# Layer 1: deeper condition ring, ELU intermediates folded into the weighted-sum tile, and a respread schedule for the next batch's prologue

A Trainium2 kernel in raw Bass, reviewed for correctness before it was run.

## The reference

~~~python
import numpy as np
import jax
import jax.numpy as jnp
def _softmax(x, axis=-1):
    return jax.nn.softmax(x, axis=axis)
def _gelu(x):
    return jax.nn.gelu(x, approximate=True)
def _silu(x):
    return jax.nn.silu(x)
def _sigmoid(x):
    return jax.nn.sigmoid(x)
def _layernorm(x, axis=-1, eps=1e-5):
    m = jnp.mean(x, axis=axis, keepdims=True)
    v = jnp.var(x, axis=axis, keepdims=True)
    return (x - m) / jnp.sqrt(v + eps)
def _scatter_add(tgt, idx, src, axis=0):
    return tgt.at[idx].add(src)
def _segment_sum(src, seg, n):
    return jax.ops.segment_sum(src, seg, n)
kernel_name = 'mk_adj_preln_d2_adj_256_83421f'
def setup_inputs(seed: int = 0):
    np.random.seed(seed)
    _w = jnp.asarray
    def _rec_inputs():
        import jax
        import jax.numpy as jnp
        _gk = jax.random.key(seed)
        x = -0.0005207 + 1.001 * jax.random.normal(jax.random.fold_in(_gk, 1), (8, 2048, 256), jnp.float32)
        _a = jax.random.bernoulli(jax.random.fold_in(_gk, 2), 0.015625, (2048, 2048))
        _a = jnp.logical_or(_a, jnp.swapaxes(_a, -1, -2))
        _a = jnp.logical_or(_a, jnp.eye(2048, dtype=bool))
        adj = _a.astype(jnp.int32)
        return x, adj
    x, adj = _rec_inputs()
    def _L0_gnn_setup():
        import jax, jax.numpy as jnp
        import numpy as np
        import math
        CHUNK = 256
        NUM_HEADS = 4
        EPS = 1e-05
        key = jax.random.key(seed)
        ks = jax.random.split(key, 12)
        B, N, F = (4, 2048, 256)
        x = jax.random.normal(ks[0], (B, N, F), dtype=jnp.float32)
        adj_matrix = jax.random.randint(ks[1], (N, N), 0, 2, dtype=jnp.int32)
        s = 1.0 / math.sqrt(F)
        Wq = jax.random.normal(ks[2], (F, F), dtype=jnp.float32) * s
        bq = jnp.zeros((F,), dtype=jnp.float32)
        Wk = jax.random.normal(ks[3], (F, F), dtype=jnp.float32) * s
        bk = jnp.zeros((F,), dtype=jnp.float32)
        Wv = jax.random.normal(ks[4], (F, F), dtype=jnp.float32) * s
        bv = jnp.zeros((F,), dtype=jnp.float32)
        Wo = jax.random.normal(ks[5], (F, F), dtype=jnp.float32) * s
        bo = jnp.zeros((F,), dtype=jnp.float32)
        gamma = jnp.ones((F,), dtype=jnp.float32)
        beta = jnp.zeros((F,), dtype=jnp.float32)
        return {'x': x, 'adj_matrix': adj_matrix, 'Wq': Wq, 'bq': bq, 'Wk': Wk, 'bk': bk, 'Wv': Wv, 'bv': bv, 'Wo': Wo, 'bo': bo, 'gamma': gamma, 'beta': beta}
    _L0_gnn_all = _L0_gnn_setup()
    _L0_gnn_in = {k: v for k, v in _L0_gnn_all.items() if k in ('Wq', 'bq', 'Wk', 'bk', 'Wv', 'bv', 'Wo', 'bo', 'gamma', 'beta', )}
    del _L0_gnn_all
    def _L1_gnn_setup():
        import jax, jax.numpy as jnp
        import numpy as np
        IN_DIM = 256
        OUT_DIM = 64
        NUM_HEADS = 4
        ALPHA = 0.2
        NEG_INF = -9000000000000000.0
        key = jax.random.key(seed)
        k1, k2, k3, k4 = jax.random.split(key, 4)
        B, N = (4, 2048)
        h = jax.random.normal(k1, (B, N, IN_DIM), dtype=jnp.float32)
        adj = jax.random.randint(k2, (N, N), 0, 2, dtype=jnp.int32)
        W = jax.random.normal(k3, (IN_DIM, NUM_HEADS * OUT_DIM), dtype=jnp.float32) * (1.0 / np.sqrt(IN_DIM))
        a = jax.random.normal(k4, (2 * OUT_DIM,), dtype=jnp.float32) * (1.0 / np.sqrt(2 * OUT_DIM))
        return {'h': h, 'adj': adj, 'W': W, 'a': a}
    _L1_gnn_all = _L1_gnn_setup()
    _L1_gnn_in = {k: v for k, v in _L1_gnn_all.items() if k in ('W', 'a', )}
    del _L1_gnn_all
    return {
        "x": x,
        "adj": adj,
        "L0_gnn_Wq": _L0_gnn_in["Wq"],
        "L0_gnn_bq": _L0_gnn_in["bq"],
        "L0_gnn_Wk": _L0_gnn_in["Wk"],
        "L0_gnn_bk": _L0_gnn_in["bk"],
        "L0_gnn_Wv": _L0_gnn_in["Wv"],
        "L0_gnn_bv": _L0_gnn_in["bv"],
        "L0_gnn_Wo": _L0_gnn_in["Wo"],
        "L0_gnn_bo": _L0_gnn_in["bo"],
        "L0_gnn_gamma": _L0_gnn_in["gamma"],
        "L0_gnn_beta": _L0_gnn_in["beta"],
        "L1_gnn_W": _L1_gnn_in["W"],
        "L1_gnn_a": _L1_gnn_in["a"],
    }
def reference(x, adj, L0_gnn_Wq, L0_gnn_bq, L0_gnn_Wk, L0_gnn_bk, L0_gnn_Wv, L0_gnn_bv, L0_gnn_Wo, L0_gnn_bo, L0_gnn_gamma, L0_gnn_beta, L1_gnn_W, L1_gnn_a):
    import jax
    import jax.numpy as jnp
    def _L0_gnn_ref(x, adj_matrix, Wq, bq, Wk, bk, Wv, bv, Wo, bo, gamma, beta):
        import jax, jax.numpy as jnp
        import numpy as np
        import math
        CHUNK = 256
        NUM_HEADS = 4
        EPS = 1e-05
        B, N, Fin = x.shape
        H = NUM_HEADS
        Dout = Wq.shape[0]
        Dh = Dout // H
        Nc = N // CHUNK
        q = (x @ Wq.T + bq).reshape(B, N, H, Dh).transpose(0, 2, 1, 3)
        k = (x @ Wk.T + bk).reshape(B, N, H, Dh).transpose(0, 2, 1, 3)
        v = (x @ Wv.T + bv).reshape(B, N, H, Dh).transpose(0, 2, 1, 3)
        kc = k.reshape(B, H, Nc, CHUNK, Dh)
        vc = v.reshape(B, H, Nc, CHUNK, Dh)
        scores = jnp.einsum('bhnd,bhjcd->bhnjc', q, kc) / jnp.sqrt(jnp.asarray(Dh, dtype=q.dtype))
        scores = jnp.clip(scores, -10.0, 10.0)
        mask = adj_matrix.reshape(N, Nc, CHUNK)[None, None]
        scores = jnp.where(mask == 0, jnp.asarray(-10.0, scores.dtype), scores)
        attn = jax.nn.softmax(scores, axis=-1)
        ctx = jnp.einsum('bhnjc,bhjcd->bhnd', attn, vc)
        ctx = ctx.transpose(0, 2, 1, 3).reshape(B, N, Dout)
        out = ctx @ Wo.T + bo
        out = out + x
        mu = jnp.mean(out, axis=-1, keepdims=True)
        var = jnp.mean(jnp.square(out - mu), axis=-1, keepdims=True)
        out = (out - mu) * jax.lax.rsqrt(var + EPS) * gamma + beta
        return out
    def _L1_gnn_ref(h, adj, W, a):
        import jax, jax.numpy as jnp
        import numpy as np
        IN_DIM = 256
        OUT_DIM = 64
        NUM_HEADS = 4
        ALPHA = 0.2
        NEG_INF = -9000000000000000.0
        B, N, _ = h.shape
        H, D = (NUM_HEADS, OUT_DIM)
        q = (h @ W).reshape(B, N, H, D)
        a_src, a_dst = (a[:D], a[D:])
        e_src = jnp.einsum('bnhd,d->bnh', q, a_src)
        e_dst = jnp.einsum('bnhd,d->bnh', q, a_dst)
        e = e_src[:, :, None, :] + e_dst[:, None, :, :]
        e = jnp.where(e >= 0, e, ALPHA * e)
        mask = (adj > 0)[None, :, :, None]
        e = jnp.where(mask, e, NEG_INF)
        attn = jax.nn.softmax(e, axis=2)
        h_prime = jnp.einsum('bijh,bjhd->bihd', attn, q)
        return jax.nn.elu(h_prime.reshape(B, N, H * D))
    h = jnp.maximum(_layernorm(x, axis=-1), 0.0)
    x = x + _L0_gnn_ref(h, adj, L0_gnn_Wq, L0_gnn_bq, L0_gnn_Wk, L0_gnn_bk, L0_gnn_Wv, L0_gnn_bv, L0_gnn_Wo, L0_gnn_bo, L0_gnn_gamma, L0_gnn_beta)
    h = jnp.maximum(_layernorm(x, axis=-1), 0.0)
    x = x + _L1_gnn_ref(h, adj, L1_gnn_W, L1_gnn_a)
    return x
_drawn_inputs = setup_inputs
def setup_inputs(seed=0):
    import zlib
    import numpy as np
    out = dict(_drawn_inputs(seed))
    spreads = {'L0_gnn_bq': (0.0, 0.8),
     'L0_gnn_bk': (0.0, 0.8),
     'L0_gnn_bv': (0.0, 0.1),
     'L0_gnn_bo': (0.0, 0.401),
     'L0_gnn_gamma': (1.0, 0.2),
     'L0_gnn_beta': (0.0, 0.1)}
    factors = {'L1_gnn_a': 4.396}
    for name, (base, spread) in spreads.items():
        noise = np.random.default_rng([zlib.crc32(name.encode()), seed]).standard_normal(out[name].shape)
        drawn = base * np.exp(spread * noise) if base else spread * noise
        out[name] = jnp.asarray(drawn.astype(out[name].dtype))
    for name, factor in factors.items():
        out[name] = (out[name] * factor).astype(out[name].dtype)
    return out
~~~

## The kernel before

This version passed the check below.

Parts that the change does not touch are left out, as marked.

~~~python
import math
from contextlib import ExitStack
import concourse.bass as bass
from concourse import mybir
ALU = mybir.AluOpType
ACT = mybir.ActivationFunctionType
AX = mybir.AxisListType
F32 = mybir.dt.float32
F32R = mybir.dt.float32r
F16 = mybir.dt.float16
I32 = mybir.dt.int32
U8 = mybir.dt.uint8
RMAX = bass.bass_isa.ReduceOp.max
P = 128
B, N, F = 8, 2048, 256
H, D = 4, 64
E1 = D + 1
CHUNK = 256
NC = N // CHUNK
JC = CHUNK // P
NT = N // P
STRIP = 512
NS = N // STRIP
IT = STRIP // P
KC = F // P
STEPS = NC * H
EPS = 1e-5
CLIP = 10.0
SCALE = 1.0 / math.sqrt(D)
P_LOW = math.exp(-2 * CLIP)
LIFT = 10.0 * math.log(2.0)
# ... lines 32 to 39 left out
def mask_block(nc, adj, ident16, mask8, mask_dram):
    with ExitStack() as ctx:
        sb = lambda name, shape, dt: ctx.enter_context(nc.sbuf_tensor(name, shape, dt))
        sem = lambda name: ctx.enter_context(nc.semaphore(name))
        adj_in = sb("adj_in", [P, 2, N], I32)
        adj16 = sb("adj16", [P, 2, N], F16)
        adj_t = [ctx.enter_context(nc.psum_tensor(f"adj_t{k}", [P, NT, P], F16)) for k in range(2)]
# ... lines 47 to 96 left out
T_USES, K_USES, V_USES = NT // 2, NS * H // 2, NT // 2
Q_USES = H // 2
PROLOGUE_USES = T_USES + K_USES + V_USES + Q_USES
STRIP_USES = STEPS + Q_USES + 2
W_AT = 2
BATCH_USES = PROLOGUE_USES + NS * STRIP_USES - Q_USES
SLOTS = 3
assert BATCH_USES % SLOTS == 0 and STRIP_USES % SLOTS == 0
STRIP_ACTS = Q_USES + STEPS
BATCH_ACTS = K_USES + NS * STRIP_ACTS
PROBS = 4
LAG = 2
OUTS = 2
def layer0_block(nc, x, wq_t, bq, wk_t, bk, wv_t, bv, wo_t, bo, gamma, beta, x1, mask8):
    with ExitStack() as ctx:
        sb = lambda name, shape, dt=F32: ctx.enter_context(nc.sbuf_tensor(name, shape, dt))
        ps = lambda name, shape, dt=F32: ctx.enter_context(nc.psum_tensor(name, shape, dt))
        sem = lambda name: ctx.enter_context(nc.semaphore(name))
# ... lines 115 to 190 left out
        Y_CHAIN = 7
# ... lines 192 to 219 left out
        def _(pool):
# ... lines 221 to 232 left out
            with pool.Fori(0, B) as b:
                pool.wait_ge(moments_done, b + 1)
                nc.gpsimd.tensor_tensor(rstd[:, :], moments[:, :, 1], eps_s[:, :], ALU.add).then_inc(var_eps_done, 1)
                pool.wait_ge(var_eps_done, b + 1)
                nc.gpsimd.tensor_tensor(rstd[:, :], rstd[:, :], neg_half[:, :], ALU.pow).then_inc(rstd_done, 1)
                for k in range(T_USES):
                    pool.wait_ge(slot_filled, b * BATCH_USES + t_use(k) + 1)
                    pool_gate(nc, pool_cell)
                    pair = hs[:, 2 * k:2 * k + 2, :]
                    nc.gpsimd.tensor_scalar(pair, pair, 0.0, None, ALU.max).then_inc(h_relu_done, 1)
                    pool.wait_ge(h_relu_done, b * T_USES + k + 1)
                    nc.gpsimd.tensor_tensor(pair, pair, bo_s[:, :].unsqueeze(1).to_broadcast([P, 2, F]),
                                            ALU.add).then_inc(h_res_done, 1)
                with pool.Fori(0, NS) as s:
                    g = b * NS + s
                    for c in range(1, NC):
                        for h in range(H):
# ... lines 250 to 253 left out
                            nc.gpsimd.tensor_tensor(ctx_sum[:, :, h, :], ctx_sum[:, :, h, :], ctx_part[:, h, :, :],
                                                    ALU.add).then_inc(ctx_added, 1)
                    pool.wait_ge(y_moments_done, g + 1)
                    across = lambda v: v.unsqueeze(2).to_broadcast([P, IT, F])
# ... lines 258 to 273 left out
        def _(pe):
# ... lines 275 to 280 left out
            with pe.Fori(0, B) as b:
# ... lines 282 to 321 left out
                def turn(s, use, slot):
# ... lines 323 to 329 left out
                    last.then_inc(slot_filled, 1)
                def project(turned, use, slot):
                    fill(use)
                    freed(turned)
# ... lines 334 to 389 left out
        def _(act):
            act.wait_ge(consts_ready, 2)
            act.wait_ge(consts_loaded, 16 * len(consts))
            with act.Fori(0, B) as b:
# ... lines 394 to 404 left out
                def make_bound(strip, c, clipped):
                    act.wait_ge(slot_free, clipped + 1 + SLOTS)
                    nc.scalar.activation(bound[:, c % 2, :, :], mask8[:, c * JC:(c + 1) * JC, bass.ds(strip * STRIP, STRIP)],
                                         ACT.Identity, bias=low[:, 0:1]).then_inc(bound_ready, 1)
                def queries(qu, use, slot):
                    act.wait_ge(slot_filled, use + 1)
# ... lines 411 to 414 left out
                def strip_body(s, has_before, has_next):
                    us = u0 + strip_base(s)
                    for i in range(STEPS):
# ... lines 418 to 420 left out
                        nc.scalar.activation(slot[:, :, :], slot[:, :, :], ACT.Exp,
                                             bias=shift[:, 0:1], scale=SCALE).then_inc(act_done, 1)
                        c, h = divmod(i, H)
                        if h == 1 and 2 <= c + 1 < NC:
# ... lines 425 to 440 left out
        def _(dve):
# ... lines 442 to 445 left out
            with dve.Fori(0, B) as b:
# ... lines 447 to 464 left out
                for k in range(T_USES):
                    dve.wait_ge(slot_filled, u0 + t_use(k) + 1)
                    nc.vector.tensor_scalar(h_t[:, :, 2 * k * P:(2 * k + 2) * P], slots[t_use(k) % SLOTS][:, :, 0:2 * P],
                                            0.0, None, ALU.max).then_inc(slot_free, 1)
                for s in range(NS):
                    for hp in range(H // 2):
# ... lines 471 to 492 left out
                def queries(qu, acted, slot):
                    dve.wait_ge(act_done, acted)
                    for r in range(2):
                        h = 2 * qu + r
                        last = nc.vector.scalar_tensor_tensor(q_lo[:, h, :], slot[:, r, :],
                                                              bq_s[:, h:h + 1], q_hi[:, h, :].bitcast(F32),
                                                              ALU.add, ALU.subtract)
                    last.then_inc(slot_free, 1)
                def close(s, use, slot):
# ... lines 502 to 505 left out
                    nc.vector.tensor_tensor(y[:, :, :].rearrange("p t f -> p (t f)"),
                                            slot[:, :, :].rearrange("p r n -> p (r n)"),
                                            hs[:, bass.ds(s * IT, IT), :].rearrange("p t f -> p (t f)"),
                                            ALU.add).then_inc(slot_free, 1)
                def close_statistics(s, use):
                    g = b * NS + s
# ... lines 512 to 520 left out
                def strip_body(s, has_before, has_next):
# ... lines 522 to 525 left out
                    def clip(i):
# ... lines 527 to 530 left out
                        nc.vector.scalar_tensor_tensor(probs[:, i % PROBS, :, :], slot_at(s, at(i, has_before))[:, :, :],
                                                             P_LOW, bound[:, (i // H) % 2, :, :], ALU.max, ALU.min)\
                            .then_inc(slot_free, 1)
                    def invert(i):
# ... lines 535 to 564 left out
                    else:
                        copy_turned(us + end, slot_at(s, end))
                        close(s, us + end + 1, slot_at(s, end + 1))
                        close_statistics(s, us + end + 1)
                for qu in range(Q_USES):
                    queries(qu, a0 + K_USES + qu + 1, slot_at(0, qu - Q_USES))
                strip_body(0, False, True)
                with dve.Fori(1, NS - 1) as s:
                    strip_body(s, True, True)
                strip_body(NS - 1, True, False)
BF16 = mybir.dt.bfloat16
WIDE = F + 2 * H
HALF = N // 2
HT = HALF // P
HALVES = 2
UNITS = H * HALVES
BSTEPS = UNITS * NT
RING = 4
CONDS = 2
PRO = 2
T_PAIRS = IT // 2
STRIP_PRO = T_PAIRS + IT + 1
BATCH_PRO = NS * STRIP_PRO
PLAIN = 4
MIXED = 6
PAIRS = NT // 2
SUM_W = 2 * E1
PER_BANK = 3
BANKS = -(-HT // PER_BANK)
SIGN_SCALE = 2.0 ** 80
SD_ROWS = IT * 2 * H
def layer1_block(nc, x1, w, a, out, mask_dram, s_dram, d_dram):
    with ExitStack() as ctx:
        sb = lambda name, shape, dt=F32: ctx.enter_context(nc.sbuf_tensor(name, shape, dt))
        ps = lambda name, shape, dt=F32: ctx.enter_context(nc.psum_tensor(name, shape, dt))
        sem = lambda name: ctx.enter_context(nc.semaphore(name))
        mask16 = sb("mask16", [P, NT, N], F16)
# ... lines 602 to 610 left out
        eps1 = sb("eps1", [P, IT])
        neg_one = sb("neg_one", [P, 1])
        dve_cell = sb("dve_cell1", [P, 1])
        xs = sb("x1_s", [P, 2, IT, F])
# ... lines 615 to 626 left out
        d_rel = sb("d_rel", [P, NT, H])
        b_big = sb("b_big", [P, NT, H])
        b_small = sb("b_small", [P, NT, H])
        a_next = sb("a_next", [P, NT, 2, H])
        a_now = sb("a_now", [P, NT, 2, H])
        d_sign = sb("d_sign", [P, NT, H])
        sign = sb("sign", [P, NT, H])
        x32 = sb("x32", [P, NT, 2, E1])
        x_plain = sb("x_plain", [P, H, PAIRS, PLAIN, E1], F16)
        x_mixed = sb("x_mixed", [P, H, PAIRS, MIXED, E1], F16)
        s_all = sb("s_all", [P, 2, N])
        cond = sb("cond", [P, CONDS, HALF], BF16)
        u = sb("u", [P, RING, HALF], F16)
        u2 = sb("u2", [P, RING // 2, HALF], F16)
        den = sb("den", [P, HT, 2])
        rc = sb("rc", [P, HT])
        rate = sb("rate", [P, HT * 2])
        t = sb("t", [P, HT * 2, D])
        v1 = sb("v1", [P, HT, D])
        e = sb("e", [P, HT, D])
        o_s = sb("o_s", [P, NT, F])
        sums = [ps(f"sums{k}", [P, BANKS, STRIP]) for k in range(HALVES)]
        pro = [ps(f"pro{k}", [P, STRIP]) for k in range(PRO)]
        consts_loaded = sem("w_loaded")
        consts_ready = sem("consts1_ready")
        w_chain = sem("w_chain")
        w_ready = sem("w_ready")
        ones_ready = sem("ones_ready")
        mask_loaded = sem("mask_loaded")
        x_loaded = [sem("x1_loaded0"), sem("x1_loaded1")]
        stats_done = sem("stats1_done")
        moments_done = sem("moments1_done")
        var_eps_done = sem("var_eps1_done")
        rstd_done = sem("rstd1_done")
        norm_done = sem("norm1_done")
        pro_filled = sem("pro_filled")
        pro_free = sem("pro_free")
        s_stored = [sem("s_stored0"), sem("s_stored1")]
# ... lines 665 to 686 left out
        v1_done = sem("v1_done")
        elu_done = sem("elu_done")
        b_signed = sem("b_signed")
        x_part_done = sem("x_part_done")
        e_done = sem("e_done")
        res_loaded = [sem("res_loaded0"), sem("res_loaded1")]
        out_ready = sem("out_ready")
        out_stored = [sem("out_stored0"), sem("out_stored1")]
        consts = [(w_s[:, :, 0:F], w.rearrange("(c p) o -> p c o", p=P)),
# ... lines 696 to 710 left out
        def _(sp):
# ... lines 712 to 717 left out
            def store_s(pb, k):
                sp.wait_ge(pro_free, pro_freed(s_use(pb, k)))
                for t in range(IT):
                    first = k * STRIP + t * P
                    sp.dma_start(s_dram[pb][:, first:first + P], sd_rows[t * 2 * H:t * 2 * H + H, k % 2, :])\
                        .then_inc(s_stored[k % 2], 16)
            def load_s(b, h, guard):
# ... lines 725 to 739 left out
            def store_out(b, half):
                sp.wait_ge(out_ready, b * UNITS + UNITS - HALVES + half + 1)
                tiles = slice(half * HT, (half + 1) * HT)
                sp.dma_start(rows(out[b])[:, tiles, :], o_s[:, tiles, :]).then_inc(out_stored[half], 16)
# ... lines 744 to 751 left out
            for half in range(HALVES):
                load_res(0, half, False)
            def batch(b, first, last):
                for m in range(UNITS):
                    if m in (0, 2, 4):
# ... lines 757 to 777 left out
        def _(pool):
# ... lines 779 to 790 left out
            def inverse_std(pb, k):
                pool.wait_ge(moments_done, pb * NS + k + 1)
                nc.gpsimd.tensor_tensor(rstd[:, :], moments[:, :, 1], eps1[:, :], ALU.add).then_inc(var_eps_done, 1)
                pool.wait_ge(var_eps_done, pb * NS + k + 1)
                nc.gpsimd.tensor_tensor(rstd[:, :], rstd[:, :], neg_half1[:, :], ALU.pow).then_inc(rstd_done, 1)
# ... lines 796 to 801 left out
        def _(pe):
# ... lines 803 to 808 left out
            def transposes(pb, k, pair):
# ... lines 810 to 816 left out
                last.then_inc(pro_filled, 1)
            def project(pb, k, t):
                if t % 2 == 0:
                    pe.wait_ge(pro_free, pro_freed(t_use(pb, k, t // 2)))
# ... lines 821 to 831 left out
            def step(b, m, j):
# ... lines 833 to 841 left out
                else:
                    pe.wait_ge(u_made, RING + n + 1)
                for t in range(HT):
                    group = sums[m % HALVES][:, t // PER_BANK, (t % PER_BANK) * SUM_W:(t % PER_BANK + 1) * SUM_W]
                    cols = slice(t * P, (t + 1) * P)
                    ends = j == NT - 1 and (t % PER_BANK == PER_BANK - 1 or t == HT - 1)
                    if j % 2 == 0:
                        for part in range(PLAIN):
                            side = part // 2
                            left = u[:, j % RING, cols] if side == 0 else u2[:, j // 2 % 2, cols]
                            last = nc.tensor.matmul(group[:, side * E1:(side + 1) * E1], left, x_plain[:, h, j // 2, part, :],
                                                    start=(j == 0 and t % PER_BANK == 0 and part == 0), stop=False,
                                                    skip_group_check=True)
                    else:
                        for part in range(2):
                            nc.tensor.matmul(group[:, :], u[:, j % RING, cols],
                                             x_mixed[:, h, j // 2, 2 * part:2 * part + 2, :].rearrange("p k e -> p (k e)"),
                                             start=False, stop=False, skip_group_check=True)
                        for part in range(2):
                            last = nc.tensor.matmul(group[:, E1:SUM_W], mask16[:, j, i0 + t * P:i0 + (t + 1) * P],
                                                    x_mixed[:, h, j // 2, 4 + part, :],
                                                    start=False, stop=(ends and part == 1), skip_group_check=True)
                last.then_inc(u_used, 1)
            for k in range(NS):
                for pair in range(T_PAIRS):
                    transposes(0, k, pair)
                for t in range(IT):
                    project(0, k, t)
                turn_s(0, k)
            def batch(b, last):
                for m in range(UNITS):
                    k = m - 1
                    begins = 0 <= k < NS and not last
                    ends = 0 <= k - 1 < NS and not last
                    for j in range(NT):
                        step(b, m, j)
                        if ends and j == 0:
                            project(b + 1, k - 1, 2)
                        if ends and j == 3:
                            project(b + 1, k - 1, 3)
                        if ends and j == 7:
                            turn_s(b + 1, k - 1)
                        if begins and j == 8:
                            transposes(b + 1, k, 0)
                        if begins and j == 11:
                            transposes(b + 1, k, 1)
                        if begins and j == 12:
                            project(b + 1, k, 0)
                        if begins and j == 15:
                            project(b + 1, k, 1)
            with pe.Fori(0, B - 1) as b:
                batch(b, False)
            batch(B - 1, True)
        @block.scalar
        def _(act):
            act.wait_ge(consts_ready, 2)
            def relu_t(pb, k, pair):
                act.wait_ge(pro_filled, t_use(pb, k, pair) + 1)
                nc.scalar.activation(h_t[:, :, pair * 2 * P:(pair + 1) * 2 * P],
                                     bank(k, pair)[:, :].rearrange("p (c n) -> p c n", c=KC), ACT.Relu).then_inc(pro_free, 1)
            def keep_q(pb, k, t):
                if k == 0 and t == 0 and not (isinstance(pb, int) and pb == 0):
                    act.wait_ge(x_mul_done, pb * H)
                act.wait_ge(pro_filled, q_use(pb, k, t) + 1)
                tile = k * IT + t
                acc = bank(k, T_PAIRS + t)
                nc.scalar.activation(q_s[:, tile, :].rearrange("p (h e) -> p h e", e=E1)[:, :, 0:D],
                                     acc[:, 0:F].rearrange("p (h d) -> p h d", d=D), ACT.Copy)
                nc.scalar.activation(sd[:, tile, :, :].rearrange("p s h -> p (s h)"), acc[:, F:WIDE], ACT.Copy).then_inc(pro_free, 1)
            def keep_s(pb, k):
                if not (isinstance(pb, int) and pb == 0 and k < 2):
                    act.wait_ge(s_stored[k % 2], (pb * (NS // 2) + k // 2) * IT * 16)
                act.wait_ge(pro_filled, s_use(pb, k) + 1)
                nc.scalar.activation(sd_rows[:, k % 2, :], bank(k, T_PAIRS + IT)[0:SD_ROWS, 0:P], ACT.Copy).then_inc(pro_free, 1)
            def weights(pb):
                act.wait_ge(z_parts_done, pb + 1)
                if not (isinstance(pb, int) and pb == 0):
                    act.wait_ge(x_mul_done, pb * H)
                nc.scalar.activation(b_big[:, :, :], d_rel[:, :, :], ACT.Exp, bias=lift[:, 0:1])
                nc.scalar.activation(b_small[:, :, :], d_rel[:, :, :], ACT.Exp, bias=lift[:, 0:1], scale=0.2)
                nc.scalar.activation(a_next[:, :, 0, :], z_neg[:, :, :], ACT.Exp, bias=zero[:, 0:1], scale=0.8)
                nc.scalar.activation(a_next[:, :, 1, :], z_pos[:, :, :], ACT.Exp, bias=zero[:, 0:1], scale=-0.8)\
                    .then_inc(ab_done, 1)
            def high(pb, h, guard):
                act.wait_ge(x_mul_done, pb * H + h + 1)
                if guard:
                    act.wait_ge(u_used, RING + (pb - 1) * BSTEPS + (h + 1) * HALVES * NT)
                nc.scalar.activation(x_plain[:, h, :, 0:PLAIN:2, :], x32[:, 0:NT:2, :, :], ACT.Copy)
                nc.scalar.activation(x_mixed[:, h, :, 0:2, :], x32[:, 1:NT:2, :, :], ACT.Copy).then_inc(x_high_done, 1)
            def signs(b, first):
                if not first:
                    act.wait_ge(cond_ready, b * BSTEPS)
                act.wait_ge(pro_free, pro_freed(q_use(b, NS - 1, IT - 1)))
                nc.scalar.activation(d_sign[:, :, :], sd[:, :, 1, :], ACT.Copy, scale=SIGN_SCALE)\
                    .then_inc(d_sign_done, 1)
            def take_a(b):
                act.wait_ge(ab_done, b + 1)
                nc.scalar.activation(a_now[:, :, :, :], a_next[:, :, :, :], ACT.Copy).then_inc(a_now_done, 1)
            def compare(b, m, j):
                h = m // HALVES
                n = step_of(b, m, j)
                if m % HALVES == 0 and j == 0:
                    act.wait_ge(s_loaded[h % 2], (b * (H // 2) + h // 2 + 1) * 16)
                    if h == 0:
                        act.wait_ge(d_sign_done, b + 1)
                act.wait_ge(u_made, n + 1 + RING - CONDS)
                first = (m % HALVES) * HALF
                nc.scalar.activation(cond[:, j % CONDS, :],
                                     s_all[:, h % 2, first:first + HALF],
                                     ACT.Relu, bias=d_sign[:, j, h:h + 1], scale=SIGN_SCALE).then_inc(cond_ready, 1)
            def exponent(b, m):
                f = b * UNITS + m
                act.wait_ge(v1_done, f + 1)
                nc.scalar.activation(e[:, :, :], v1[:, :, :], ACT.Exp, bias=neg_one[:, 0:1]).then_inc(e_done, 1)
            act.wait_ge(ones_ready, 2)
            for k in range(NS):
                for pair in range(T_PAIRS):
                    relu_t(0, k, pair)
                for t in range(IT):
                    keep_q(0, k, t)
                keep_s(0, k)
            weights(0)
            high(0, 0, False)
            high(0, 1, False)
            def batch(b, first, last):
                signs(b, first)
                for m in range(UNITS):
                    prev = (b, m - 1) if m else (b - 1, UNITS - 1)
                    has_prev = m > 0 or not first
                    k = m - 1
                    begins = 0 <= k < NS and not last
                    ends = 0 <= k - 1 < NS and not last
                    for j in range(NT):
                        compare(b, m, j)
                        if ends and j == 0:
                            keep_q(b + 1, k - 1, 0)
                        if ends and j == 3:
                            keep_q(b + 1, k - 1, 1)
                        if j == 14 and m >= 6 and not last:
                            high(b + 1, m - 6, True)
                        if j == 14 and m < 2:
                            high(b, m + 2, not first)
                        if ends and j == 4:
                            keep_q(b + 1, k - 1, 2)
                        if j == 5 and m == 6 and not last:
                            weights(b + 1)
                        if ends and j == 7:
                            keep_q(b + 1, k - 1, 3)
                        if ends and j == 11:
                            keep_s(b + 1, k - 1)
                        if begins and j == 12:
                            relu_t(b + 1, k, 0)
                        if begins and j == 15:
                            relu_t(b + 1, k, 1)
                        if j == 14 and has_prev:
                            exponent(*prev)
                        if j == 15 and m == 0:
                            take_a(b)
            batch(0, True, False)
            with act.Fori(1, B - 1) as b:
                batch(b, False, False)
            batch(B - 1, False, True)
            exponent(B - 1, UNITS - 1)
        @block.vector
        def _(dve):
            dve.sem_inc(u_made, RING)
            dve.sem_inc(evicted, HALVES)
            dve.wait_ge(consts_ready, 1)
            nc.vector.memset(q_s[:, :, :], 1.0).then_inc(ones_ready, 2)
            dve.wait_ge(consts_loaded, 16 * len(consts))
            for c in range(KC):
                if c:
# ... lines 1014 to 1019 left out
                for k in range(2):
                    last = nc.vector.tensor_reduce(w_s[:, c, F + k * H:F + (k + 1) * H], wa[:, k, :, :], AX.X, ALU.add)
                last.then_inc(*((w_chain, 1) if c < KC - 1 else (w_ready, 1)))
            def statistics(pb, k):
# ... lines 1024 to 1039 left out
            def top_of_tiles(pb):
                dve.wait_ge(pro_free, pro_freed(q_use(pb, NS - 1, IT - 1)))
                if not (isinstance(pb, int) and pb == 0):
                    dve.wait_ge(d_max_stored, pb * 16)
                nc.vector.tensor_reduce(d_max[:, :], sd[:, :, 1, :].rearrange("p t h -> p h t"), AX.X, ALU.max)\
                    .then_inc(d_max_done, 1)
            def top_of_all(pb):
                dve.wait_ge(d_all_loaded, (pb + 1) * 16)
                nc.vector.tensor_reduce(d_top[:, :], d_all.rearrange("p (q h) -> p h q", h=H), AX.X, ALU.max)\
                    .then_inc(d_top_done, 1)
            def relative(pb):
                dve.wait_ge(d_top_done, pb + 1)
                if not (isinstance(pb, int) and pb == 0):
                    dve.wait_ge(ab_done, pb)
                top = d_top[:, :].unsqueeze(1).to_broadcast([P, NT, H])
                nc.vector.tensor_tensor(z[:, :, :], sd[:, :, 0, :], top, ALU.add)
                nc.vector.tensor_tensor(d_rel[:, :, :], sd[:, :, 1, :], top, ALU.subtract).then_inc(zd_done, 1)
            def split_z(pb):
                dve.wait_ge(zd_done, pb + 1)
                nc.vector.tensor_scalar(z_neg[:, :, :], z[:, :, :], 0.0, None, ALU.min)
                nc.vector.tensor_scalar(z_pos[:, :, :], z[:, :, :], 0.0, None, ALU.max).then_inc(z_parts_done, 1)
            def sign_b(pb):
                dve.wait_ge(ab_done, pb + 1)
                nc.vector.tensor_tensor(b_small[:, :, :], b_small[:, :, :], sign[:, :, :], ALU.mult).then_inc(b_signed, 1)
            def weigh(pb, h, side):
                if side == 0:
                    if not (isinstance(pb, int) and pb == 0 and h == 0):
                        dve.wait_ge(x_part_done, 2 * (pb * H + h))
                    dve.wait_ge(b_signed, pb + 1)
# ... lines 1069 to 1085 left out
            def pick(b, m, j):
                n = step_of(b, m, j)
                first = (m % HALVES) * HALF
                dve.wait_ge(cond_ready, n + 1)
                dve.wait_ge(u_used, n + 1)
                nc.vector.tensor_tensor(u[:, j % RING, :], cond[:, j % CONDS, :], mask16[:, j, first:first + HALF],
                                        ALU.min).then_inc(u_made, 1)
            def rest(b, m, j):
                n = step_of(b, m, j)
                first = (m % HALVES) * HALF
                dve.wait_ge(u_made, RING + n + 1)
                nc.vector.tensor_tensor(u2[:, j // 2 % 2, :], mask16[:, j, first:first + HALF], u[:, j % RING, :],
                                        ALU.subtract).then_inc(u2_ready, 1)
            def banks(m):
                acc = sums[m % HALVES]
                full = (BANKS - 1) * PER_BANK
                wide = acc[:, 0:BANKS - 1, 0:PER_BANK * SUM_W].rearrange("p k (q c) -> p k q c", c=E1)
                rest_ = acc[:, BANKS - 1, 0:(HT - full) * SUM_W].rearrange("p (q c) -> p q c", c=E1)
                return 2 * full, wide, rest_
            def den_parts(b, m):
                dve.wait_ge(u_used, RING + step_of(b, m, NT - 1) + 1)
                dve.wait_ge(a_now_done, b + 1)
                n, wide, rest_ = banks(m)
                first = (m % HALVES) * HT
                rates = a_now[:, first:first + HT, :, m // HALVES]
                flat = den[:, :, :].rearrange("p q s -> p (q s)")
                nc.vector.tensor_tensor(flat[:, 0:n].rearrange("p (k q) -> p k q", k=BANKS - 1), wide[:, :, :, D],
                                        rates[:, 0:n // 2, :].rearrange("p (k q) s -> p k q s", k=BANKS - 1)
                                        .rearrange("p k q s -> p k (q s)"), ALU.mult)
                nc.vector.tensor_tensor(flat[:, n:2 * HT], rest_[:, :, D], rates[:, n // 2:HT, :].rearrange("p q s -> p (q s)"),
                                        ALU.mult).then_inc(den_parts_done, 1)
            def den_sum(b, m):
                dve.wait_ge(den_parts_done, b * UNITS + m + 1)
                nc.vector.tensor_tensor(den[:, :, 0], den[:, :, 0], den[:, :, 1], ALU.add).then_inc(den_done, 1)
            def invert(b, m):
                dve.wait_ge(den_done, b * UNITS + m + 1)
                nc.vector.reciprocal(rc[:, :], den[:, :, 0]).then_inc(rc_done, 1)
            def rates_of(b, m):
                dve.wait_ge(rc_done, b * UNITS + m + 1)
                first = (m % HALVES) * HT
                nc.vector.tensor_tensor(rate[:, :].rearrange("p (q s) -> p q s", s=2), a_now[:, first:first + HT, :, m // HALVES],
                                        rc[:, :].unsqueeze(2).to_broadcast([P, HT, 2]), ALU.mult).then_inc(rate_done, 1)
            def weighted(b, m):
                dve.wait_ge(rate_done, b * UNITS + m + 1)
                n, wide, rest_ = banks(m)
                nc.vector.tensor_tensor(t[:, 0:n, :].rearrange("p (k q) d -> p k q d", k=BANKS - 1), wide[:, :, :, 0:D],
                                        rate[:, 0:n].rearrange("p (k q) -> p k q", k=BANKS - 1).unsqueeze(3)
                                        .to_broadcast([P, BANKS - 1, n // (BANKS - 1), D]), ALU.mult)
                nc.vector.tensor_tensor(t[:, n:2 * HT, :], rest_[:, :, 0:D],
                                        rate[:, n:2 * HT].unsqueeze(2).to_broadcast([P, 2 * HT - n, D]),
                                        ALU.mult).then_inc(evicted, 1)
            def value_plus_one(b, m):
                f = b * UNITS + m
                dve.wait_ge(evicted, HALVES + f + 1)
                nc.vector.scalar_tensor_tensor(v1[:, :, :], t[:, 0:2 * HT:2, :], 1.0, t[:, 1:2 * HT:2, :], ALU.add, ALU.add)\
                    .then_inc(v1_done, 1)
            def elu(b, m):
                f = b * UNITS + m
                dve.wait_ge(e_done, f + 1)
                nc.vector.scalar_tensor_tensor(e[:, :, :], e[:, :, :], 1.0, v1[:, :, :], ALU.min, ALU.max).then_inc(elu_done, 1)
            def finish(b, m):
                f = b * UNITS + m
                half, h = m % HALVES, m // HALVES
                slab = o_s[:, half * HT:(half + 1) * HT, h * D:(h + 1) * D]
                dve.wait_ge(elu_done, f + 1)
                dve.wait_ge(res_loaded[half], (b + 1) * 16)
                nc.vector.scalar_tensor_tensor(slab, e[:, :, :], -1.0, slab, ALU.add, ALU.add).then_inc(out_ready, 1)
            for k in range(NS):
                statistics(0, k)
                aggregate(0, k)
                normalize(0, k)
            top_of_tiles(0)
            top_of_all(0)
            relative(0)
            split_z(0)
            sign_b(0)
            for h in range(2):
                weigh(0, h, 0)
                weigh(0, h, 1)
                low(0, h, 0)
                low(0, h, 1)
                back(0, h)
            dve.wait_ge(mask_loaded, 16)
            def batch(b, first, last):
                for m in range(UNITS):
                    prev = (b, m - 1) if m else (b - 1, UNITS - 1)
                    has_prev = m > 0 or not first
                    k = m - 1
                    side_work = 0 <= k < NS and not last
                    for j in range(NT):
                        pick(b, m, j)
# ... lines 1177 to 1185 left out
                        if has_prev:
                            if j == 4:
                                den_parts(*prev)
                            if j == 5:
                                den_sum(*prev)
                            if j == 6:
                                invert(*prev)
                            if j == 7:
                                rates_of(*prev)
                            if j == 8:
                                weighted(*prev)
                            if j == 9:
                                value_plus_one(*prev)
                            if j == 14:
                                elu(*prev)
                            if j == 15:
                                finish(*prev)
                        if not last:
                            if m == 5 and j == 9:
                                top_of_tiles(b + 1)
                            if m == 5 and j == 15:
                                top_of_all(b + 1)
                            if m == 6 and j == 0:
                                relative(b + 1)
                            if m == 6 and j == 1:
                                split_z(b + 1)
                            if m == 6 and j == 8:
                                sign_b(b + 1)
                        built = (b + 1, m - 6) if m >= 6 and not last else (b, m + 2) if m < 2 else None
                        if built and j in (10, 11):
                            weigh(*built, j - 10)
                        closed = (b + 1, 0) if m == 7 and not last else (b, m + 1) if 0 <= m < 3 and not (m == 0 and first) else None
                        if closed and j in (2, 3):
                            low(*closed, j - 2)
                        if closed and j == 4:
                            back(*closed)
            batch(0, True, False)
            with dve.Fori(1, B - 1) as b:
                batch(b, False, False)
            batch(B - 1, False, True)
            for closing in (den_parts, den_sum, invert, rates_of, weighted, value_plus_one, elu, finish):
                closing(B - 1, UNITS - 1)
_INS = ["x", "adj", "L0_gnn_Wq", "L0_gnn_bq", "L0_gnn_Wk", "L0_gnn_bk", "L0_gnn_Wv", "L0_gnn_bv",
        "L0_gnn_Wo", "L0_gnn_bo", "L0_gnn_gamma", "L0_gnn_beta", "L1_gnn_W", "L1_gnn_a"]
def build(nc, x, adj, wq_t, bq, wk_t, bk, wv_t, bv, wo_t, bo, gamma, beta, w, a, out):
    x1 = nc.dram_tensor("x1", [B, N, F], F32).ap()
    mask_dram = nc.dram_tensor("mask_t", [P, NT, N], U8).ap()
    s_dram = nc.dram_tensor("s_turned", [B, H, N], F32).ap()
    d_dram = nc.dram_tensor("d_tops", [B, P, H], F32).ap()
    with nc.sbuf_tensor("mask8", [P, NT, N], U8) as mask8:
        with nc.sbuf_tensor("ident16", [P, P], F16) as ident16:
# ... lines 1237 to 1239 left out
def kernel(**inputs):
# ... lines 1241 to 1245 left out
    for name in _INS:
# ... lines 1247 to 1251 left out
        args.append(nc.dram_tensor(f"in_{name}", a.shape, mybir.dt.from_np(a.dtype), kind="ExternalInput").ap())
    args.append(nc.dram_tensor("out", [B, N, F], F32, kind="ExternalOutput").ap())
# ... lines 1254 to 1257 left out
~~~

## The change

The change lets ScalarE run up to four compare steps ahead of VectorE by raising `CONDS` from 2 to 4. The 4 KiB per partition this costs is recovered by making `v1` and `e` the even and odd slabs of `t`, with the ELU chain computed in place. The next batch's `turn_s`, projections, evacuations and weight building move to other steps of the unit, so that each consumer comes well after its producer and the engines stall less.

~~~diff
--- before.py
+++ after.py
@@ -579,9 +579,9 @@
 HALVES = 2
 UNITS = H * HALVES
 BSTEPS = UNITS * NT
 RING = 4
-CONDS = 2
+CONDS = 4
 PRO = 2
 T_PAIRS = IT // 2
 STRIP_PRO = T_PAIRS + IT + 1
 BATCH_PRO = NS * STRIP_PRO
@@ -641,10 +641,10 @@
         den = sb("den", [P, HT, 2])
         rc = sb("rc", [P, HT])
         rate = sb("rate", [P, HT * 2])
         t = sb("t", [P, HT * 2, D])
-        v1 = sb("v1", [P, HT, D])
-        e = sb("e", [P, HT, D])
+        v1 = t[:, 0:2 * HT:2, :]
+        e = t[:, 1:2 * HT:2, :]
         o_s = sb("o_s", [P, NT, F])
         sums = [ps(f"sums{k}", [P, BANKS, STRIP]) for k in range(HALVES)]
         pro = [ps(f"pro{k}", [P, STRIP]) for k in range(PRO)]
         consts_loaded = sem("w_loaded")
@@ -874,22 +874,22 @@
                     begins = 0 <= k < NS and not last
                     ends = 0 <= k - 1 < NS and not last
                     for j in range(NT):
                         step(b, m, j)
-                        if ends and j == 0:
+                        if ends and j == 1:
+                            project(b + 1, k - 1, 1)
+                        if ends and j == 2:
                             project(b + 1, k - 1, 2)
-                        if ends and j == 3:
+                        if ends and j == 5:
                             project(b + 1, k - 1, 3)
-                        if ends and j == 7:
+                        if ends and j == 9:
                             turn_s(b + 1, k - 1)
                         if begins and j == 8:
                             transposes(b + 1, k, 0)
                         if begins and j == 11:
                             transposes(b + 1, k, 1)
-                        if begins and j == 12:
+                        if begins and j == 14:
                             project(b + 1, k, 0)
-                        if begins and j == 15:
-                            project(b + 1, k, 1)
             with pe.Fori(0, B - 1) as b:
                 batch(b, False)
             batch(B - 1, True)
         @block.scalar
@@ -951,9 +951,9 @@
                                      ACT.Relu, bias=d_sign[:, j, h:h + 1], scale=SIGN_SCALE).then_inc(cond_ready, 1)
             def exponent(b, m):
                 f = b * UNITS + m
                 act.wait_ge(v1_done, f + 1)
-                nc.scalar.activation(e[:, :, :], v1[:, :, :], ACT.Exp, bias=neg_one[:, 0:1]).then_inc(e_done, 1)
+                nc.scalar.activation(e, v1, ACT.Exp, bias=neg_one[:, 0:1]).then_inc(e_done, 1)
             act.wait_ge(ones_ready, 2)
             for k in range(NS):
                 for pair in range(T_PAIRS):
                     relu_t(0, k, pair)
@@ -972,28 +972,28 @@
                     begins = 0 <= k < NS and not last
                     ends = 0 <= k - 1 < NS and not last
                     for j in range(NT):
                         compare(b, m, j)
-                        if ends and j == 0:
+                        if ends and j == 1:
+                            relu_t(b + 1, k - 1, 1)
+                        if ends and j == 4:
                             keep_q(b + 1, k - 1, 0)
-                        if ends and j == 3:
+                        if j == 15 and m >= 6 and not last:
+                            high(b + 1, m - 6, True)
+                        if j == 15 and m < 2:
+                            high(b, m + 2, not first)
+                        if ends and j == 7:
                             keep_q(b + 1, k - 1, 1)
-                        if j == 14 and m >= 6 and not last:
-                            high(b + 1, m - 6, True)
-                        if j == 14 and m < 2:
-                            high(b, m + 2, not first)
-                        if ends and j == 4:
+                        if j == 7 and m == 6 and not last:
+                            weights(b + 1)
+                        if ends and j == 8:
                             keep_q(b + 1, k - 1, 2)
-                        if j == 5 and m == 6 and not last:
-                            weights(b + 1)
-                        if ends and j == 7:
+                        if ends and j == 11:
                             keep_q(b + 1, k - 1, 3)
-                        if ends and j == 11:
+                        if ends and j == 15:
                             keep_s(b + 1, k - 1)
-                        if begins and j == 12:
+                        if begins and j == 14:
                             relu_t(b + 1, k, 0)
-                        if begins and j == 15:
-                            relu_t(b + 1, k, 1)
                         if j == 14 and has_prev:
                             exponent(*prev)
                         if j == 15 and m == 0:
                             take_a(b)
@@ -1136,21 +1136,21 @@
                                         ALU.mult).then_inc(evicted, 1)
             def value_plus_one(b, m):
                 f = b * UNITS + m
                 dve.wait_ge(evicted, HALVES + f + 1)
-                nc.vector.scalar_tensor_tensor(v1[:, :, :], t[:, 0:2 * HT:2, :], 1.0, t[:, 1:2 * HT:2, :], ALU.add, ALU.add)\
+                nc.vector.scalar_tensor_tensor(v1, v1, 1.0, e, ALU.add, ALU.add)\
                     .then_inc(v1_done, 1)
             def elu(b, m):
                 f = b * UNITS + m
                 dve.wait_ge(e_done, f + 1)
-                nc.vector.scalar_tensor_tensor(e[:, :, :], e[:, :, :], 1.0, v1[:, :, :], ALU.min, ALU.max).then_inc(elu_done, 1)
+                nc.vector.scalar_tensor_tensor(e, e, 1.0, v1, ALU.min, ALU.max).then_inc(elu_done, 1)
             def finish(b, m):
                 f = b * UNITS + m
                 half, h = m % HALVES, m // HALVES
                 slab = o_s[:, half * HT:(half + 1) * HT, h * D:(h + 1) * D]
                 dve.wait_ge(elu_done, f + 1)
                 dve.wait_ge(res_loaded[half], (b + 1) * 16)
-                nc.vector.scalar_tensor_tensor(slab, e[:, :, :], -1.0, slab, ALU.add, ALU.add).then_inc(out_ready, 1)
+                nc.vector.scalar_tensor_tensor(slab, e, -1.0, slab, ALU.add, ALU.add).then_inc(out_ready, 1)
             for k in range(NS):
                 statistics(0, k)
                 aggregate(0, k)
                 normalize(0, k)
@@ -1200,21 +1200,21 @@
                                 elu(*prev)
                             if j == 15:
                                 finish(*prev)
                         if not last:
-                            if m == 5 and j == 9:
+                            if m == 5 and j == 10:
                                 top_of_tiles(b + 1)
-                            if m == 5 and j == 15:
+                            if m == 6 and j == 0:
                                 top_of_all(b + 1)
-                            if m == 6 and j == 0:
+                            if m == 6 and j == 1:
                                 relative(b + 1)
-                            if m == 6 and j == 1:
+                            if m == 6 and j == 2:
                                 split_z(b + 1)
                             if m == 6 and j == 8:
                                 sign_b(b + 1)
                         built = (b + 1, m - 6) if m >= 6 and not last else (b, m + 2) if m < 2 else None
-                        if built and j in (10, 11):
-                            weigh(*built, j - 10)
+                        if built and j in (9, 10):
+                            weigh(*built, j - 9)
                         closed = (b + 1, 0) if m == 7 and not last else (b, m + 1) if 0 <= m < 3 and not (m == 0 and first) else None
                         if closed and j in (2, 3):
                             low(*closed, j - 2)
                         if closed and j == 4:
~~~

## The check

The check is the build for the chip, then a run in the instruction-level simulator with its race detector on. The run must end, and the outputs must be finite and agree with the reference within bounds. The ways it can end:

A. it passes
B. a data race: two accesses to the same memory (SBUF, PSUM or DRAM) that nothing orders, a PSUM bank conflict among them
C. a semaphore race: a wait that different increments can meet, or an increment or clear that is not ordered with a wait and can change what the wait sees
D. deadlock or hang: instructions wait on each other for ever, whether the build finds the cycle, the simulator stops, or the run times out
E. NaN or inf turns up in an output or on the way
F. wrong values: finite, but they differ from the reference by more than the check allows
G. a read of memory that was never written or still holds another tile's data, or an access out of bounds
H. the build refuses the kernel: no space, an operand or instruction that the hardware rules do not allow, or a check of the builder such as low-precision accumulation
I. the chip stops the program with an error

## The review, before the run

**Space.** `cond` grows from 2·1024·2 B = 4 KiB to 8 KiB per partition. `v1` and `e` free 8·64·4 B = 2 KiB each. The total is unchanged.

**Condition ring.** `compare` waits `u_made >= n + 1 + RING - CONDS`, which is now `n + 1`. `u_made` starts at 4, so this means that pick n−4 is done, and pick n−4 is the last reader of slot `j % 4`. Safe.

**`t`, `v1`, `e` aliasing.**
- `value_plus_one` waits `evicted` before it reads `t`, and writes the even slabs through the same pattern it reads.
- `exponent` waits `v1_done` before it overwrites the odd slabs. `elu` waits `e_done` and `finish` waits `elu_done`.
- The next `weighted` follows `finish` on the same queue, behind the waits on `den_parts_done`, `den_done`, `rc_done` and `rate_done`.
- The ELU algebra and the shapes ([P, 8, 64]) are unchanged.

**`a_now`.** `take_a` at m=0, j=15 still follows `exponent(*prev)`, whose `v1_done` comes after `rates_of`. Safe.

**Moved VectorE work.** `top_of_tiles` at m=5, j=10 needs `keep_q(…, 3)` at ScalarE j=11. That needs only pick 7 and the projection issued at PE j=5. `weights` at j=7 follows `split_z` at j=2 and precedes `sign_b` at j=8. `weigh` at j=9, 10 precedes `high` at j=15. No cycle found.

**The two `pro` banks.** This place deserves the least trust. `pro_filled` and `pro_free` are plain counts. Each wait names a use number, and it is valid only if uses are filled and freed in numeric order. The helper definitions are not shown, but the prologue order and `STRIP_PRO = T_PAIRS + IT + 1` give seven uses per strip: two transposes, four projections, then the turned s. Banks alternate.

In units m=2, 3 and 4 both `ends` (strip k−1) and `begins` (strip k) hold. The old order was `turn_s` at j=7 then `transposes(k, 0)` at j=8 on PE, and `keep_s` at j=11 then `relu_t(k, 0)` at j=12 on ScalarE. The new code has `if ends and j == 9: turn_s` after `if begins and j == 8: transposes`. On ScalarE it has `relu_t(b + 1, k, 0)` at j=14 before `keep_s(b + 1, k - 1)` at j=15. Both pairs are now reversed against the numbering.

Take b=0, m=2, building batch 1, and count frees without any starting credit:
- Strip 0 holds uses 28–34. Use 34 is the turned s, in bank 0. Strip 1 begins at use 35 (bank 1) and use 36 (bank 0).
- `keep_q(1, 0, 3)` brings the frees to 34. PE then fills use 35 and afterwards use 34.
- `relu_t(1, 1, 0)` waits for 36 fills, so both are present. It frees use 35, and the count becomes 35.
- `transposes(1, 1, 1)`, use 36, needs bank 0 and so waits for use 34 to be freed, which is count 35. `relu_t` has just met that. `keep_s(1, 0)`, the real reader of bank 0, comes later, after `exponent` and `compare(15)`.

Nothing therefore orders the PE write of bank 0 against the ScalarE read in `keep_s`. `keep_s` reads rows 0–31 and the transposes write that quadrant too. The Trainium skill's PSUM page says a TensorE write and a ScalarE read of one bank and quadrant at the same time raise a collision.

The same miscount reaches SBUF. `store_s` does `sp.wait_ge(pro_free, pro_freed(s_use(pb, k)))`. Count 35 lets its DMA read `sd_rows[…, 0, :]` before or while `keep_s` writes it. Stale s rows for batch 1 would follow if the race were not reported.

**Deadlock.** PE stalls at j=8 until ScalarE j=11 (needs pick 7), and at j=11 until ScalarE j=14 (needs pick 10, so PE step 6). At j=14 it waits for ScalarE j=15 (needs pick 11, so step 7). All are reachable, so the run goes on into the race.

**Semaphore race.** All these increments of `pro_free` come from ScalarE in program order. Which one meets the wait is determined, so the fault is in the data accesses.

Chances: A 4%, B 84%, C 3%, D 3%, E 1%, F 4%, G 1%, H 0%, I 0%.

Forecast: B

## The result

The version failed with a data race.

~~~text
PsumBankConflict: PSUM bank conflict (core 0): PE WRITE(pro0) and the earlier Activation READ(pro0) both use PSUM bank 6, partitions 0-31, and nothing orders them: the earlier instruction is Activation instruction #1672 and engine PE is only synchronized with Activation instructions through #1669. Two engines may not access one 2048-byte PSUM bank within the same 32-partition quadrant at the same time, reads included and whether or not their bytes overlap (here partitions 0-31 on Activation and 0-127 on PE): the bank is one single-ported RAM per partition and the hardware does not arbitrate. On trn2 the NEFF runs to completion and NRT reports TRAINIUM_NC_ERROR_TYPE_PSUM_COLLISION (NRT_EXEC_COMPLETED_WITH_ERR, code 1004), a colliding read can return corrupted data and a colliding Activation or DVE write is mostly dropped; measured for every pairing of a PE write, an Activation read or write and a DVE read or write in one block, clean across quadrants and across banks. Order the two with a semaphore wait, or put them on different banks. (neuron-cc's scheduler fences such pairs, in a pass concourse does not run; Tile serializes the accesses to each PSUM bank.)
Prior Instruction I-15179 : ACT Activation wait:S[pro_filled]>=35 out=[dt.float32@sd_rows_set:[[256, 32], [1, 128]]] in=[dt.float32@pro0_set:[[512, 32], [1, 128]], 0, 1, 0] func=ActivationFunctionType.Copy  update:S[pro_free]++1
Current Instruction I-7629 :  PE Matmult wait:S[pro_free]>=R[PE_tmp_7626] out=[dt.float32@pro0_set:[[512, 128], [1, 128]]] in=[dt.float32@ident1_set:[[128, 128], [1, 128]], dt.float32@x1_s_set+1536:[[2048, 128], [1, 128]]] start_tensor_calc=True stop_tensor_calc=True is_transpose=True tile_size=(128, 128) tile_position=(0, 0) 
~~~

## The repair

A later version passed the same check. Against the failing version:

~~~diff
--- before.py
+++ after.py
@@ -869,32 +869,26 @@
                     project(0, k, t)
                 turn_s(0, k)
             def batch(b, last):
                 for m in range(UNITS):
                     k = m - 1
                     begins = 0 <= k < NS and not last
                     ends = 0 <= k - 1 < NS and not last
                     for j in range(NT):
                         step(b, m, j)
-                        if ends and j == 1:
-                            project(b + 1, k - 1, 1)
-                        if ends and j == 2:
-                            project(b + 1, k - 1, 2)
-                        if ends and j == 5:
-                            project(b + 1, k - 1, 3)
+                        if ends and j in (1, 2, 4, 6):
+                            project(b + 1, k - 1, (1, 2, 4, 6).index(j))
                         if ends and j == 9:
                             turn_s(b + 1, k - 1)
-                        if begins and j == 8:
+                        if begins and j == 10:
                             transposes(b + 1, k, 0)
-                        if begins and j == 11:
+                        if begins and j == 13:
                             transposes(b + 1, k, 1)
-                        if begins and j == 14:
-                            project(b + 1, k, 0)
             with pe.Fori(0, B - 1) as b:
                 batch(b, False)
             batch(B - 1, True)
         @block.scalar
         def _(act):
             act.wait_ge(consts_ready, 2)
             def relu_t(pb, k, pair):
                 act.wait_ge(pro_filled, t_use(pb, k, pair) + 1)
                 nc.scalar.activation(h_t[:, :, pair * 2 * P:(pair + 1) * 2 * P],
@@ -967,38 +961,32 @@
                 signs(b, first)
                 for m in range(UNITS):
                     prev = (b, m - 1) if m else (b - 1, UNITS - 1)
                     has_prev = m > 0 or not first
                     k = m - 1
                     begins = 0 <= k < NS and not last
                     ends = 0 <= k - 1 < NS and not last
                     for j in range(NT):
                         compare(b, m, j)
-                        if ends and j == 1:
+                        if ends and j == 0:
+                            relu_t(b + 1, k - 1, 0)
+                        if ends and j == 3:
                             relu_t(b + 1, k - 1, 1)
-                        if ends and j == 4:
-                            keep_q(b + 1, k - 1, 0)
+                        if ends and j in (7, 8, 10, 12):
+                            keep_q(b + 1, k - 1, (7, 8, 10, 12).index(j))
                         if j == 15 and m >= 6 and not last:
                             high(b + 1, m - 6, True)
                         if j == 15 and m < 2:
                             high(b, m + 2, not first)
-                        if ends and j == 7:
-                            keep_q(b + 1, k - 1, 1)
                         if j == 7 and m == 6 and not last:
                             weights(b + 1)
-                        if ends and j == 8:
-                            keep_q(b + 1, k - 1, 2)
-                        if ends and j == 11:
-                            keep_q(b + 1, k - 1, 3)
                         if ends and j == 15:
                             keep_s(b + 1, k - 1)
-                        if begins and j == 14:
-                            relu_t(b + 1, k, 0)
                         if j == 14 and has_prev:
                             exponent(*prev)
                         if j == 15 and m == 0:
                             take_a(b)
             batch(0, True, False)
             with act.Fori(1, B - 1) as b:
                 batch(b, False, False)
             batch(B - 1, False, True)
             exponent(B - 1, UNITS - 1)
~~~

## Which parts matter

Each of these was run through the same check:

- only the part of the repair at lines 878 to 891 (from `if ends and j == 1:`) of the failing version: failed with a data race, as before
- only the part of the repair at lines 976 to 979 (from `if ends and j == 1:`) of the failing version: failed with a data race ("RaceCondition: Single-core race (core 0) / WRITE(h1_t) without proper synchronization with prior op WRITE(h1_t) which is Activation instruction #1640, but this WRITE is only synchronized with Activation instructions through #1637. / Prior Instruction I-15117 : ACT Activation wait:S[pro_filled]>=29 out=[dt.float32@h1_t_set:[[1024, 128], [512, 2], [1, 256]]] in=[dt.float32@pro0_set:[[512, 128], [1, 512]], 0, 1, 0] func=ActivationFunctionType.Relu  update:S[pro_free]++1")
- only the part of the repair at lines 984 to 995 (from `if ends and j == 7:`) of the failing version: deadlocked ("DeadlockException: Deadlock detected! / simulate(): machine quiescent with 24 timeline(s) still parked — deadlock: /   core 0 I-15153: parked on SemWait { wait: SyncWait { sync_type: semaphore, id: 161, ant_name: Some("u_made"), wait_mode: sem_ge_imm, wait_value: Some(44), wait_reg: None }, receive_overhead_ns: 8 }")
- the repair without its part at lines 878 to 891 (from `if ends and j == 1:`) of the failing version: failed with a data race, as before
- the repair without its part at lines 976 to 979 (from `if ends and j == 1:`) of the failing version: deadlocked ("DeadlockException: Deadlock detected! / simulate(): machine quiescent with 22 timeline(s) still parked — deadlock: /   core 0 I-15157: parked on SemWait { wait: SyncWait { sync_type: semaphore, id: 161, ant_name: Some("u_made"), wait_mode: sem_ge_imm, wait_value: Some(46), wait_reg: None }, receive_overhead_ns: 8 }")
- the repair without its part at lines 984 to 995 (from `if ends and j == 7:`) of the failing version: failed with a data race ("RaceCondition: Single-core race (core 0) / WRITE(h1_t) without proper synchronization with prior op WRITE(h1_t) which is Activation instruction #1640, but this WRITE is only synchronized with Activation instructions through #1637. / Prior Instruction I-15117 : ACT Activation wait:S[pro_filled]>=29 out=[dt.float32@h1_t_set:[[1024, 128], [512, 2], [1, 256]]] in=[dt.float32@pro0_set:[[512, 128], [1, 512]], 0, 1, 0] func=ActivationFunctionType.Relu  update:S[pro_free]++1")

## Why

**The rule that broke.** `pro_filled` and `pro_free` are plain counts. A wait names a use number; when PE fills or ScalarE frees out of numeric order, another use's increment can meet that wait. `STRIP_PRO = T_PAIRS + IT + 1` gives 7 uses per strip, and the uses alternate between two banks. For batch 1, strip 0 holds uses 28–34 (34 is the turned s) and strip 1 begins at 35.

**The lines.** Before the change, use 34 came before use 35 on both engines: `turn_s` at j=7 then `transposes(…, 0)` at j=8, and `keep_s` at j=11 then `relu_t(…, 0)` at j=12. The change moved `turn_s` to j=9, `keep_s` to j=15 and `relu_t(b + 1, k, 0)` to j=14. Both pairs are now reversed in every unit where `begins` and `ends` both hold. The first is m=2 of batch 0.

**The events there.**
- Uses 0–33 are freed, which makes 34 frees without starting credit.
- PE fills use 35 and then use 34. `relu_t(1, 1, 0)` frees use 35, so the count is 35.
- `transposes(1, 1, 1)`, use 36, reuses bank 0 and needs 35 frees, meant to include use 34. The free of use 35 stands in for it, although `keep_s(1, 0)`, later on ScalarE, need not have read the bank.

**The message agrees.** The earlier instruction waits `S[pro_filled]>=35`, writes `sd_rows_set` and reads 32 partitions of `pro0_set`, so it is `keep_s(1, 0)`. PE is synchronised through #1669. In code order `relu_t` is followed by `exponent`, `compare(…, 15)` and `keep_s`, so `keep_s` at #1672 puts `relu_t` at exactly #1669. The PE operand `x1_s_set+1536` fits tile 2 of the second buffer (1024 + 512), pair 1 of strip 1.

**The repair.** PE now runs projections at j = 1, 2, 4, 6, `turn_s` at 9 and transposes at 10 and 13. ScalarE keeps `keep_s` at j=15 and moves `relu_t(…, 0)` to j=0 of the next unit. Both engines walk the uses in numeric order, so every count again means its use. This is a cure.

**What the part runs decide.**
- PE part alone: race as before. ScalarE still frees 35 before 34.
- Everything but the PE part: also a race as before, with its message not printed. By the code, PE still fills 35 before 34, so the transposes' fill can meet `keep_s`'s wait for 35 and nothing orders `keep_s` after `turn_s`. Repairing one engine alone was therefore not enough.
- The two ScalarE parts are one move. With the first but not the second, `relu_t(1, 0, 0)` runs twice, at m=1 j=14 and m=2 j=0. That is the `h1_t` race (`pro_filled>=29`), made by the split.
- With the second but not the first, `relu_t(…, 0)` and `keep_q` 1–3 are gone, so frees are missing. With the second alone, PE executes step 34 and then waits at j=2 in `project(1, 0, 2)`, use 32, for 31 frees, of which only 30 come. Picks then end at 38 and `u_made` at 43. `compare` for step 43 is later in its own queue and parks on 44, as printed. With the PE part added, the same stall falls after step 36, and 46 is printed.

**Not involved.** `CONDS = 4`, the `v1`/`e` aliasing in `t` and the moved VectorE steps all stay in the passing version.

**Not settled.** The exact spacing of the projections looks like pacing. A smaller repair to try would only swap each reversed pair: `transposes(…, 0)` after `turn_s`, and `relu_t(…, 0)` after `keep_s` (not run). By the code, `store_s`'s wait could also pass before `keep_s` writes `sd_rows`, but no printed message reports that.

## On a chip

It can fail there. The Trainium skill's page on PSUM says that a TensorE write and a ScalarE read of one bank and quadrant at the same time raise `PSUM_COLLISION` and that colliding reads return wrong data. Even without overlap in time, the code lets the transposes overwrite the turned s before `keep_s` reads it; which of these would happen on a given run is not shown.

## The review in hindsight

The review was right, down to the instruction pair. The deciding step was to treat `pro_filled` and `pro_free` as counts that are "valid only if uses are filled and freed in numeric order", and then to compare old and new order on each engine: "Both pairs are now reversed against the numbering." With numbers it reached `transposes(1, 1, 1)` passing on count 35 while `keep_s(1, 0)`, "the real reader of bank 0, comes later, after `exponent` and `compare(15)`". The tool's #1669 and #1672 match that spacing.

It worked out only the reversed frees. It named PE's reversed fills but did not follow them on their own: with ScalarE back in order, `keep_s`'s wait for 35 fills could be met by the transposes. In the version under review `relu_t` first waits for 36 fills, so the forecast did not depend on it. The repair without its PE part still raced, and by the code the fill order is what it leaves wrong.

## What to carry to other kernels

When one counting semaphore serves several buffers in rotation, write out the use numbers in code order on each engine after any rescheduling. If the producer fills or the consumer frees in another order, a wait for a count can be met by another use's increment and leave the use it names unprotected. Look especially where the tail of one stage and the head of the next share a loop body, since moving either can swap them. Check both sides: here restoring the order on PE alone, or on ScalarE alone, still raced.
